# Graph network: convolution, selective state scan, graph attention and top-p attention

A Trainium2 kernel in Tile, and a series of changes to it. Each change is traced through the code, then its result is given.

The kernel runs a graph aggregation layer, a graph convolution whose rows feed a selective state scan, a graph attention layer and a diffused attention with top-p selection. In the scan part the generator `convolve` streams normalized tiles into `hTs`, `head` prepares each chunk's `dt` and `du`, and the main loop takes 16 states per chunk, with `dA` on the scalar engine, the scan and `product` on the vector engine and sums by transposes into PSUM. `gate_input` fills `szs[c]` with the gate projection, which passes through SiLU before `gate` multiplies it by the scan's output; `gated` and `residual` project the result back into `X`. Chunks grow by 1, 2, 3 and then 4 tiles of 128 rows, and most PSUM results share the single `ps` slot of pool `l1p`. Dependencies traced on the tiles and the release of slots order the engines, and `tc.issue_after`, through `chained` and `decaying`, fixes the order of some vector and scalar instructions.

## The inputs

The reference program's inputs, by name, type and shape:

~~~text
x: float32 [3327, 256]
adj: float32 [3327, 3327]
L0_gnn_W: float32 [256, 512]
L1_gnn_gcn_w: float32 [256, 256]
L1_gnn_gcn_b: float32 [256]
L1_gnn_ln_g: float32 [256]
L1_gnn_ln_b: float32 [256]
L1_gnn_w_in: float32 [256, 1024]
L1_gnn_conv_w: float32 [512, 4]
L1_gnn_conv_b: float32 [512]
L1_gnn_w_xp: float32 [512, 48]
L1_gnn_w_dt: float32 [16, 512]
L1_gnn_b_dt: float32 [512]
L1_gnn_A_log: float32 [512, 16]
L1_gnn_D_skip: float32 [512]
L1_gnn_w_out: float32 [512, 256]
L2_gnn_W: float32 [256, 256]
L2_gnn_attn_src: float32 [1, 256]
L2_gnn_attn_dst: float32 [1, 256]
L3_gnn_W1: float32 [64, 256]
L3_gnn_W2: float32 [64, 64]
L3_gnn_W3: float32 [64, 256]
L3_gnn_U1: float32 [2, 256, 256]
L3_gnn_U2: float32 [2, 256, 256]
L3_gnn_ln_g: float32 [256]
L3_gnn_ln_b: float32 [256]
~~~

## The kernel

This version passes the check below. Parts that the changes do not touch are left out, as marked.

~~~python
import math
from contextlib import ExitStack, nullcontext
import concourse.bass as bass
import concourse.tile as tile
from concourse import mybir
from concourse.masks import make_identity
from concourse._compat import with_exitstack
F32 = mybir.dt.float32
BF16 = mybir.dt.bfloat16
I32 = mybir.dt.int32
AF = mybir.ActivationFunctionType
ALU = mybir.AluOpType
AX = mybir.AxisListType
PSUM = bass.MemoryType.PSUM
DRAM = bass.MemoryType.DRAM
P = 128
D = 256
EPS = 1e-5
JH = 13
J0 = 4
JC = 9
WC = 512
DI = 512
NG = DI // P
DS = 16
DTR = 16
DA = 64
BIG = 40.0
TOP_P = 0.9
NEG = -1e30
SEG = 128
RP0, RPT = 6, 6
UNDER = 24.0
HUGE = 1e38
J3 = 5
DL = 1
KC = 416
@with_exitstack
def gnn_kernel(ctx: ExitStack, tc: tile.TileContext, n: int, a: dict, out: bass.AP):
# ... lines 40 to 42 left out
    consts = ctx.enter_context(tc.tile_pool(name="consts", bufs=1))
    keep = ctx.enter_context(tc.tile_pool(name="keep", bufs=1))
    small = ctx.enter_context(tc.tile_pool(name="small", bufs=4))
    ident = consts.tile([P, P], F32, name="ident")
    make_identity(nc, ident)
    eps_t = consts.tile([P, 1], F32, name="eps_t")
    nc.vector.memset(eps_t, EPS)
    rdeg = consts.tile([P, nt], F32, name="rdeg")
    X = keep.tile([P, nt, D], F32, name="X")
    F = keep.tile([P, nt, D + 1], F32, name="F")
    col = keep.tile([P, nt, 2], F32, name="col")
    def load(pool, name):
        t = pool.tile(list(a[name].shape), F32, name=name)
        nc.sync.dma_start(t, a[name])
        return t
    def load_row(pool, name):
        src = a[name]
        t = pool.tile([P, D], F32, name=name)
        nc.sync.dma_start(t, bass.AP(tensor=src.tensor, offset=src.offset, ap=[[0, P], [1, D]]))
        return t
    def rstd_of(dst, var):
        std = small.tile([P, var.shape[1]], F32, name="std")
        nc.scalar.activation(std, var, AF.Sqrt, bias=eps_t)
        nc.vector.reciprocal(dst, std)
    def stats(mv, y, order=lambda x: x):
        st = small.tile([P, 6], F32, name="bnst")
        order(nc.vector.bn_stats(st, y))
        nc.vector.bn_aggr(mv, st)
    def standardize(dst, y, mean, rstd):
        nc.vector.tensor_scalar(dst, y, mean, rstd, op0=ALU.subtract, op1=ALU.mult)
    def layernorm(dst, y):
        mv = small.tile([P, 2], F32, name="mv")
        stats(mv, y)
        rs = small.tile([P, 1], F32, name="rs")
        rstd_of(rs, mv[:, 1:2])
        standardize(dst, y, mv[:, 0:1], rs)
    def transposed(pool, psum, src, name):
        pt = psum.tile([P, D // P, P], F32, name="ps")
        for k in range(D // P):
            nc.tensor.transpose(pt[:, k, :], src[:, k * P:(k + 1) * P], ident)
        t = pool.tile([P, D // P, P], F32, name=name)
        nc.scalar.copy(t, pt)
        return t
    def aggregate(atp, psum, it, rhs, cols, jh=JH, source=None):
        acc = psum.tile([P, cols], F32, name="acc")
        for j0 in range(0, nt, jh):
            m = min(jh, nt - j0)
            if source is not None:
                nc.sync.dma_start(rhs[:, j0:j0 + m, :D], source[:, j0:j0 + m, :])
            at = atp.tile([P, jh, P], F32, name="at")
            nc.sync.dma_start(at[:, :m, :], a["adjT"][it][:, j0:j0 + m, :])
            for j in range(m):
                nc.tensor.matmul(acc, at[:, j, :], rhs[:, j0 + j, :],
                                 start=(j0 + j == 0), stop=(j0 + j == nt - 1))
        return acc
    def attend(pool, psum, w, rhs):
        acc = psum.tile([P, D], F32, name="acc")
        for j0 in range(0, nt, 4):
            m = min(4, nt - j0)
            pt = psum.tile([P, 4, P], F32, name="ps")
            for j in range(m):
                nc.tensor.transpose(pt[:, j, :], w[:, (j0 + j) * P:(j0 + j + 1) * P], ident)
            wt = pool.tile([P, 4, P], F32, name="wt", bufs=3)
# ... lines 106 to 110 left out
    wkq = [keep.tile([P, 2, 2 * DA], F32, name=f"wkq{h}") for h in range(2)]
    def projections(wpool, psum):
# ... lines 113 to 116 left out
        for k in range(2):
            pt = psum.tile([DA, P], F32, name="ps")
            nc.tensor.transpose(pt, w1[:, k, :], ident)
            wt = wpool.tile([DA, P], F32, name=f"w1t{k}")
            nc.scalar.copy(wt, pt)
            pw = psum.tile([P, DA], F32, name="ps")
# ... lines 123 to 125 left out
    with tc.tile_pool(name="l1b", bufs=1) as wpool, tc.tile_pool(name="l1at", bufs=2) as l1at:
        X0 = F[:, :, :D]
        with tc.tile_pool(name="l0", bufs=1) as pool, tc.tile_pool(name="l0w", bufs=2) as work, \
                tc.tile_pool(name="l0at", bufs=4) as atp, \
                tc.tile_pool(name="l0p", bufs=2, space=PSUM) as psum:
            xa = pool.tile([P, nt, D + 1], F32, name="xa")
            nc.vector.memset(xa[:, :, D:], 1.0)
            for it in range(nt):
# ... lines 134 to 138 left out
                xt = work.tile([P, D // P, P], F32, name="xt")
                nc.sync.dma_start(xt, a["xT"][:, :, it * P:(it + 1) * P])
                deg = small.tile([P, 1], F32, name="deg")
                nc.vector.tensor_scalar_add(deg, acc[:, D:D + 1], 1.0)
                nc.vector.reciprocal(rdeg[:, it:it + 1], deg)
                m = work.tile([P, D], F32, name="m")
                nc.vector.tensor_scalar_mul(m, acc[:, :D], rdeg[:, it:it + 1])
                mt = transposed(work, psum, m, "mt")
                po = psum.tile([P, D], F32, name="po")
                for k in range(4):
                    nc.tensor.matmul(po, xt[:, k, :] if k < 2 else mt[:, k - 2, :], w0[:, k, :],
                                     start=(k == 0), stop=(k == 3))
                y = work.tile([P, D], F32, name="y")
# ... lines 152 to 155 left out
        with tc.tile_pool(name="l1aw", bufs=1) as cwork, tc.tile_pool(name="l1c", bufs=2) as ch, \
                tc.tile_pool(name="l1t", bufs=3) as tmp, tc.tile_pool(name="l1s", bufs=2) as work, \
                tc.tile_pool(name="l1y", bufs=1, space=PSUM) as ypsum, \
                tc.tile_pool(name="l1p", bufs=1, space=PSUM) as psum, \
                tc.tile_pool(name="l1a", bufs=2, space=PSUM) as apsum, \
                tc.tile_pool(name="l1d", bufs=1, space=DRAM) as l1d, \
                tc.tile_pool(name="l1q", bufs=1, space=PSUM) as cpsum:
            def scratch():
                return tmp.tile([P, NG, 3 + WC], F32, name="t")
            gw = load(wpool, "gcn_w")
            w_dt = wpool.tile([32 * (NG - 1) + DTR, P + D + P], F32, name="w_dt")
# ... lines 167 to 169 left out
            def by_channel(name):
                t = wpool.tile([P, D // P], F32, name=name)
                nc.sync.dma_start(t, bass.AP(tensor=a[name].tensor, offset=a[name].offset, ap=[[1, P], [P, D // P]]))
                return t
            g1, b1 = by_channel("ln1_g"), by_channel("ln1_b")
            w_in, conv_w, conv_b, b_dt, d_skip, w_out, A = (
                load(wpool, x) for x in ("w_in", "conv_w", "conv_b", "b_dt", "D_skip", "w_out", "A_log"))
            nc.scalar.activation(A, A, AF.Exp)
            nc.vector.tensor_scalar_mul(A, A, -1.0)
            carry = wpool.tile([P, DS, NG], F32, name="carry")
            nc.vector.memset(carry, 0.0)
            last = wpool.tile([P, NG, 3], F32, name="last")
            nc.vector.memset(last, 0.0)
            w_sp = wpool.tile([P, NG, 32 * (NG - 1) + DTR], F32, name="w_sp")
            nc.vector.memset(w_sp, 0.0)
            for g in range(NG):
                nc.sync.dma_start(w_dt[32 * g:32 * g + DTR, :P], a["w_dt"][:, g * P:(g + 1) * P])
                nc.sync.dma_start(w_sp[:, :, 32 * g:32 * g + DTR], a["w_xp"][:, :, :DTR])
# ... lines 188 to 190 left out
            wg = wpool.tile([P, 2, D + 2], F32, name="wg")
# ... lines 192 to 199 left out
            mhalf = wpool.tile([P, 4], F32, name="mhalf")
            nc.vector.memset(mhalf, -0.5)
            ends = []
            while not ends or ends[-1] < npad:
                prev = ends[-1] if ends else 0
                ends.append(min(npad, prev + min(WC, (len(ends) + 1) * P)))
            nch = len(ends)
            starts = [0] + ends[:-1]
            hTs, us, szs, rows_of = {}, {}, {}, {}
            chain, decays = [], []
            def decaying(*x, **k):
                with tc.issue_after(decays[-1].ins) if decays else nullcontext():
                    decays.append(nc.scalar.activation(*x, **k))
            def chained(op, *x, **k):
                with tc.issue_after(chain[-1].ins) if chain else nullcontext():
                    chain.append(op(*x, **k))
            def power(rs, var):
                nc.gpsimd.tensor_scalar(rs, var, EPS, None, op0=ALU.add)
                nc.gpsimd.tensor_tensor(rs, rs, mhalf[:, :var.shape[1]], op=ALU.pow)
            def convolve():
                rest = []
                full = 0
                for it in range(nt):
                    cb = cpsum.tile([P, 2, D], F32, name="cb")
                    acc, tp = cb[:, 0, :], cb[:, 1, :]
                    for j in range(nt):
                        if j % JC == 0:
                            m = min(JC, nt - j)
                            at = l1at.tile([P, JC, P], F32, name="at")
                            nc.sync.dma_start(at[:, :m, :], a["adjT"][it][:, j:j + m, :])
                        nc.tensor.matmul(acc, at[:, j % JC, :], X0[:, j, :], start=(j == 0), stop=(j == nt - 1))
                        if j % JC == JC - 1:
                            if rest:
                                rest.pop(0)()
                            yield full
                    m = cwork.tile([P, D], F32, name="m")
                    nc.scalar.copy(m, acc)
                    if rest:
                        rest.pop(0)()
                    yield full
                    if rest:
                        rest.pop(0)()
                        full += 1
                    for k in range(2):
                        nc.tensor.transpose(tp[:, k * P:(k + 1) * P], m[:, k * P:(k + 1) * P], ident)
                    mt = cwork.tile([P, D], F32, name="m")
# ... lines 246 to 249 left out
                    h = cwork.tile([P, D], F32, name="hn")
                    nc.scalar.activation(h, acc, AF.Relu)
                    rs = small.tile([P, 1], F32, name="rs")
                    nb = small.tile([P, 1], F32, name="nb")
                    def measure(h=h, rs=rs, nb=nb):
                        mv = small.tile([P, 2], F32, name="mv")
                        stats(mv, h)
                        power(rs, mv[:, 1:2])
                        nc.gpsimd.tensor_scalar(nb, mv[:, 0:1], rs, -1.0, op0=ALU.mult, op1=ALU.mult)
                    def norm(h=h, rs=rs, nb=nb):
                        tc.keep_in_program_order(nc.scalar.activation(h, h, AF.Identity, scale=rs, bias=nb))
                    def turn(it=it, h=h):
                        c = next(x for x in range(nch) if it * P < ends[x])
                        i = it * P - starts[c]
                        if i == 0:
                            hTs[c] = ch.tile([P, D // P, WC], F32, name="hT")
                        pt = psum.tile([P, WC], F32, name="ps")
                        for k in range(2):
                            nc.tensor.transpose(pt[:, k * P:(k + 1) * P], h[:, k * P:(k + 1) * P], ident)
                        for k in range(2):
                            nc.scalar.activation(hTs[c][:, k, i:i + P], pt[:, k * P:(k + 1) * P], AF.Identity,
                                                 scale=g1[:, k:k + 1], bias=b1[:, k:k + 1])
                    rest = [measure, lambda: None, norm, turn]
                    while it == 0 and rest:
                        rest.pop(0)()
                    full += it == 0
                    yield full
                for step in rest:
                    step()
                    full += step is turn
                    yield full
            stream = convolve()
            done = 0
            ready, valued = 0, 0
            def pump(steps=1, tiles=0):
                nonlocal done
                while steps > 0 or done < min(tiles, nt):
                    t = next(stream, None)
                    if t is None:
                        return values()
                    done, steps = t, steps - 1
            def values():
# ... lines 292 to 296 left out
                pt = psum.tile([P, WC], F32, name="ps")
                for k in range(2):
                    nc.tensor.transpose(pt[:, k * P:(k + 1) * P], X[:, it, k * P:(k + 1) * P], ident)
                xt = cwork.tile([P, D], F32, name="m")
                nc.scalar.copy(xt, pt[:, :D])
                po = psum.tile([P, WC], F32, name="ps")
# ... lines 303 to 305 left out
                g = F[:, it, D:]
                nc.scalar.activation(g, col[:, it, 0:1], AF.Exp, scale=0.2)
                nc.scalar.mul(F[:, it, :D], po[:, :D], g)
            def project(c, g, w):
                ps = psum.tile([P, WC], F32, name="ps")
                for k in range(2):
                    nc.tensor.matmul(ps[:, :w], w_in[:, k, g * P:(g + 1) * P], hTs[c][:, k, :w],
                                     start=(k == 0), stop=(k == 1))
                return ps[:, :w]
            def head(c):
                w = ends[c] - starts[c]
                xc = scratch()
                nc.gpsimd.tensor_copy(xc[:, :, :3], last)
                u = us[c] = ch.tile([P, NG, WC], F32, name="u", bufs=1)[:, :, :w]
                for g in range(NG + 1):
                    if g < NG:
                        nc.scalar.copy(xc[:, g, 3:3 + w], project(c, g, w))
                        nc.scalar.activation(u[:, g, :], xc[:, g, 0:w], AF.Identity, scale=conv_w[:, g, 0:1],
                                             bias=conv_b[:, g:g + 1])
                    if g:
                        ug = u[:, g - 1, :]
                        for k in range(1, 4):
                            chained(nc.vector.scalar_tensor_tensor, ug, xc[:, g - 1, k:k + w], conv_w[:, g - 1, k:k + 1], ug,
                                    op0=ALU.mult, op1=ALU.add)
                    if g < NG:
                        yield None
                nc.gpsimd.tensor_copy(last, xc[:, :, w:w + 3])
                decaying(u, u, AF.Silu)
                yield None
                ps = psum.tile([P, WC], F32, name="ps")
                for g in range(NG):
                    nc.tensor.matmul(ps[:w_sp.shape[2], :w], w_sp[:, g, :], u[:, g, :],
                                     start=(g == 0), stop=(g == NG - 1))
                left = scratch()[:w_sp.shape[2], 0, :w]
                nc.scalar.copy(left, ps[:w_sp.shape[2], :w])
                bc = rows_of[c] = l1d.tile([2, DS, w], F32, name=f"bc{c}")
                for k in range(2):
                    nc.sync.dma_start(bc[k], left[32 * k + DTR:32 * k + DTR + DS])
                yield None
                v, e = (scratch()[:, :, :w] for _ in range(2))
                for g0 in range(0, NG, 2):
                    pair = [psum.tile([P, WC], F32, name="ps") for _ in range(2)]
                    with tc.high_priority():
                        for g, ps in enumerate(pair, g0):
                            k = slice(32 * g, 32 * g + DTR)
                            nc.tensor.matmul(ps[:, :w], w_dt[k, :P], left[k], start=True, stop=True)
                    for g, ps in enumerate(pair, g0):
                        nc.scalar.activation(v[:, g, :], ps[:, :w], AF.Identity, bias=b_dt[:, g:g + 1])
                        nc.scalar.activation(e[:, g, :], ps[:, :w], AF.Abs, bias=b_dt[:, g:g + 1])
                    yield None
                e1 = scratch()[:, :, :w]
                for g in range(NG):
                    nc.scalar.activation(e[:, g, :], e[:, g, :], AF.Exp, scale=-1.0)
                    nc.scalar.activation(e1[:, g, :], e[:, g, :], AF.Identity, bias=1.0)
                yield None
                chained(nc.vector.scalar_tensor_tensor, e, e1, 1.0, e, op0=ALU.subtract, op1=ALU.subtract)
                decaying(e1, e1, AF.Ln)
                yield None
                chained(nc.vector.tensor_sub, e1, e1, e)
                dt = ch.tile([P, NG, WC], F32, name="dt", bufs=2)[:, :, :w]
                chained(nc.vector.scalar_tensor_tensor, dt, v, 0.0, e1, op0=ALU.max, op1=ALU.add)
                du = ch.tile([P, NG, WC], F32, name="du", bufs=1)[:, :, :w]
                yield None
                chained(nc.vector.tensor_mul, du, dt, u)
                for g in range(NG):
                    nc.scalar.mul(u[:, g, :], u[:, g, :], d_skip[:, g:g + 1])
                yield c, dt, du
            def gate_input(c, i):
                m = us[c].shape[2] // P
                if i == 0:
                    szs[c] = ch.tile([P, WC // P, DI], F32, name="sz", bufs=1)[:, :m, :]
                ps = psum.tile([P, DI], F32, name="ps")
                for k in range(2):
                    nc.tensor.matmul(ps, hTs[c][:, k, i * P:(i + 1) * P], w_in[:, k, DI:],
                                     start=(k == 0), stop=(k == 1))
                nc.scalar.copy(szs[c][:, i, :], ps)
            hs, prods = ([cwork.tile([P, NG, WC], F32, name=f"{x}{i}") for i in range(2)] for x in ("h", "hc"))
            lines = [cwork.tile([P, 2, WC], F32, name=f"row{i}") for i in range(3)]
            def row(k):
                c, s = states[k]
                w = us[c].shape[2]
                r = lines[k % 3][:, :, :w]
                nc.sync.dma_start(r, rows_of[c][None, :, s, :].to_broadcast([P, 2, w]))
                return r
            def decay(k, g):
                c, dt, _ = xs[states[k][0]]
                w = dt.shape[2]
                dA = apsum.tile([P, WC], F32, name="dA")[:, :w]
                decaying(dA, dt[:, g, :], AF.Exp, scale=A[:, g, states[k][1]:states[k][1] + 1])
                return dA
            def feed(k):
                du = xs[states[k][0]][2]
                w = du.shape[2]
                nc.gpsimd.tensor_tensor(hs[k % 2][:, :, :w], du, rows[k][:, 0:1, :].to_broadcast([P, NG, w]), op=ALU.mult)
            def scan(k, g, dA):
                c, s = states[k]
                h = hs[k % 2][:, g, :dA.shape[1]]
                chained(nc.vector.tensor_tensor_scan, h, dA, h, initial=carry[:, s, g:g + 1] if c else 0.0,
                        op0=ALU.mult, op1=ALU.add)
            def product(k):
                h, r = hs[k % 2], rows.pop(k)
                w = r.shape[2]
                g = prods[k % 2][:, :, :w]
                chained(nc.vector.tensor_mul, g, h[:, :, :w], r[:, 1:2, :].to_broadcast([P, NG, w]))
                return g
            def add_up(ys, h, first=False, last=False):
                for i, y in enumerate(ys):
                    for g in range(NG):
                        nc.tensor.matmul(y[:, g * P:(g + 1) * P], h[:, g, i * P:(i + 1) * P], ident, is_transpose=True,
                                         start=(first and g == 0), stop=(last and g == NG - 1))
            def gate(c, ys):
                for i, y in enumerate(ys):
                    nc.vector.tensor_mul(szs[c][:, i, :], y, szs[c][:, i, :])
            def gated(c, i):
                pt = psum.tile([P, NG, P], F32, name="ps")
                for g in range(NG):
                    nc.tensor.transpose(pt[:, g, :], szs[c][:, i, g * P:(g + 1) * P], ident)
                gt = tmp.tile([P, NG, P], F32, name="gt", bufs=1)
                nc.scalar.copy(gt, pt)
                return gt
            def residual(c, i, gt):
                it = starts[c] // P + i
                po = psum.tile([P, WC], F32, name="ps")[:, :D]
                for g in range(NG):
                    nc.tensor.matmul(po, gt[:, g, :], w_out[:, g, :], start=(g == 0), stop=(g == NG - 1))
                nc.vector.tensor_add(X[:, it, :], X0[:, it, :], po)
            def back(c):
                m = szs[c].shape[1]
                mv = small.tile([P, WC // P, 2], F32, name="mvc")
                for i in range(m):
                    residual(c, i, gated(c, i))
                    stats(mv[:, i, :], X[:, starts[c] // P + i, :])
                rs = small.tile([P, WC // P], F32, name="rsc")
                power(rs[:, :m], mv[:, :m, 1])
                nb = small.tile([P, WC // P], F32, name="nbc")
                nc.gpsimd.tensor_tensor(nb[:, :m], mv[:, :m, 0], rs[:, :m], op=ALU.mult)
                nc.gpsimd.tensor_scalar(nb[:, :m], nb[:, :m], -1.0, None, op0=ALU.mult)
                yield
                for i in range(m):
                    it = starts[c] // P + i
                    x = nc.scalar.activation(X[:, it, :], X[:, it, :], AF.Identity, scale=rs[:, i:i + 1], bias=nb[:, i:i + 1])
                    if i == 0:
                        tc.keep_in_program_order(x)
                nonlocal ready
                ready = ends[c] // P
                yield
            pump(tiles=ends[0] // P)
            xs = {}
            for i, x in enumerate(head(0)):
                if i % 2:
                    pump()
            xs[0] = x
            states = [(c, s) for c in range(nch) for s in range(DS)]
            rows = {k: row(k) for k in range(2)}
            for k in range(2):
                feed(k)
            dAs = [decay(0, g) for g in range(2)]
            ys = ahead = None
            for k, (c, s) in enumerate(states):
                w = us[c].shape[2]
                if k + 2 < len(states):
                    rows[k + 2] = row(k + 2)
                for g in range(NG):
                    scan(k, g, dAs.pop(0))
                    if g < 2:
                        dAs.append(decay(k, g + 2))
                    elif k + 1 < len(states):
                        dAs.append(decay(k + 1, g - 2))
                with tc.high_priority():
                    nc.scalar.copy(carry[:, s, :], hs[k % 2][:, :, w - 1])
                if s == 7:
                    decaying(szs[c], szs[c], AF.Silu)
                if DS - 13 <= s < DS - 1 and c + 1 < nch:
                    if s == DS - 13:
                        pump(steps=0, tiles=ends[c + 1] // P)
                        ahead = head(c + 1)
                    xs[c + 1] = next(ahead)
                h = product(k)
                if k + 2 < len(states):
                    feed(k + 2)
                if s == 0:
                    if c:
                        gate(c - 1, ys)
                    ys = [ypsum.tile([P, DI], F32, name=f"y{i}") for i in range(w // P)]
# ... lines 490 to 497 left out
                if c or s % 4 < 3:
                    pump()
            gate(nch - 1, ys)
            m = us[nch - 1].shape[2] // P
            for i in range(m):
                it = starts[nch - 1] // P + i
                residual(nch - 1, i, gated(nch - 1, i))
                mv = small.tile([P, 2], F32, name="mv")
                stats(mv, X[:, it, :])
                rs, nb = (small.tile([P, 1], F32, name=x) for x in ("rs", "nb"))
                power(rs, mv[:, 1:2])
                nc.gpsimd.tensor_scalar(nb, mv[:, 0:1], rs, -1.0, op0=ALU.mult, op1=ALU.mult)
                nc.scalar.activation(X[:, it, :], X[:, it, :], AF.Identity, scale=rs, bias=nb)
                while valued < ready:
                    values()
                ready = it + 1
            while valued < nt:
                values()
    half = nt // 2 * P
    nseg = npad // SEG
    with tc.tile_pool(name="l3", bufs=1) as pool, tc.tile_pool(name="l3d", bufs=1, space=DRAM) as dram:
        kT = [pool.tile([2 * DA, half], F32, name=f"kT{p}") for p in range(2)]
        qd = [dram.tile([nt, 2 * DA, P], F32, name=f"qd{p}") for p in range(2)]
        mhalf = pool.tile([P, 1], F32, name="mhalf")
        nc.vector.memset(mhalf, -0.5)
        def power(rs, mv):
            nc.gpsimd.tensor_scalar(rs, mv[:, 1:2], EPS, None, op0=ALU.add)
            nc.gpsimd.tensor_tensor(rs, rs, mhalf, op=ALU.pow)
        def key_and_query(work, ps, p, it, xt):
            h, j = divmod(it * P, half)
            for k in range(2):
                nc.tensor.matmul(ps, wkq[h][:, k, :], xt[:, k, :], start=(k == 0), stop=(k == 1))
            key, query = (slice(x * DA, (x + 1) * DA) for x in (h, 1 - h))
            nc.scalar.copy(kT[p][key, j:j + P], ps[key, :])
            q = work.tile([2 * DA, P], F32, name="q")
            nc.scalar.copy(q[query, :], ps[query, :])
            for x in (0, DA):
                nc.sync.dma_start(qd[p][it, x:x + DA, :], q[query, :])
        def layer2_any():
            with tc.tile_pool(name="l2", bufs=1) as pool, tc.tile_pool(name="l2w", bufs=2) as work, \
                    tc.tile_pool(name="l2p", bufs=3, space=PSUM) as psum:
                wg = load(pool, "gat_w")
                asr, ads = (load_row(pool, x) for x in ("attn_src", "attn_dst"))
                H = F[:, :, :D]
                src = pool.tile([P, npad], F32, name="src")
                mv_all = pool.tile([P, nt, 2], F32, name="mv_all")
                rs_all = pool.tile([P, nt], F32, name="rs_all")
                for it in range(nt):
                    xt = transposed(work, psum, X[:, it, :], "xt")
                    po = psum.tile([P, D], F32, name="acc")
# ... lines 548 to 550 left out
                    for k, v in enumerate((asr, ads)):
                        scr = work.tile([P, D], F32, name="scr")
                        nc.vector.scalar_tensor_tensor(scr, H[:, it, :], 1.0, v, op0=ALU.mult, op1=ALU.mult,
                                                       accum_out=col[:, it, k:k + 1])
                for j0 in range(0, nt, 4):
                    m = min(4, nt - j0)
                    pt = psum.tile([P, 4, P], F32, name="ps")
                    for j in range(m):
                        nc.tensor.transpose(pt[:, j, :], col[:, j0 + j, 0:1].to_broadcast([P, P]), ident)
                    nc.scalar.copy(src[:, j0 * P:(j0 + m) * P], pt[:, :m, :].rearrange("p a b -> p (a b)"))
                for it in range(nt):
                    ad = work.tile([P, n], F32, name="ad", bufs=1)
                    nc.sync.dma_start(ad, a["adj"][it * P:(it + 1) * P, :])
                    s = work.tile([P, npad], F32, name="s")
# ... lines 565 to 570 left out
                    neg = small.tile([P, 1], F32, name="neg")
# ... lines 572 to 574 left out
                    den = small.tile([P, 1], F32, name="den")
# ... lines 576 to 579 left out
                    o = work.tile([P, D], F32, name="o")
                    nc.vector.tensor_scalar_mul(o, acc, den)
                    ex = work.tile([P, D], F32, name="ex")
# ... lines 583 to 590 left out
                for it in range(nt):
                    xt = transposed(work, psum, X[:, it, :], "xt")
                    key_and_query(work, psum.tile([P, P], F32, name="ps"), 0, it, xt)
        with tc.tile_pool(name="l2c", bufs=1) as cpool:
            fit = cpool.tile([1, 1], I32, name="fit")
            ats = [cpool.tile([P, min(JH, nt - j0), P], F32, name=f"at{j0}") for j0 in range(0, nt, JH)]
            for k, at in enumerate(ats):
                nc.sync.dma_start(at, a["adjT"][0][:, k * JH:k * JH + at.shape[1], :])
            with tc.tile_pool(name="l2a", bufs=1) as wpool, \
                    tc.tile_pool(name="l2p", bufs=3, space=PSUM) as psum:
                big = wpool.tile([P, nt, 2], F32, name="big")
                nc.scalar.activation(big, col, AF.Abs)
                m = wpool.tile([P, 2], F32, name="m")
                nc.vector.reduce_max(m, big.rearrange("p t k -> p k t"), axis=AX.X)
                pm = psum.tile([2, P], F32, name="ps")
                nc.tensor.transpose(pm, m, ident)
                m2 = wpool.tile([2, 1], F32, name="m2")
                nc.vector.reduce_max(m2, pm, axis=AX.X)
                one = wpool.tile([2, 1], F32, name="one")
                nc.vector.memset(one, 1.0)
                ps = psum.tile([1, 1], F32, name="ps")
                nc.tensor.matmul(ps, m2, one, start=True, stop=True)
                f = wpool.tile([1, 1], F32, name="f")
                nc.vector.tensor_scalar(f, ps, BIG, None, op0=ALU.is_le)
                nc.vector.tensor_copy(fit, f)
                q = cpool.tile([P, nt], F32, name="q")
                nc.scalar.activation(q, col[:, :, 0], AF.Exp, scale=0.8)
                eps = cpool.tile([P, nt], F32, name="eps")
                nc.scalar.activation(eps, col[:, :, 1], AF.Exp, scale=-1.0)
                nc.vector.tensor_scalar_mul(eps, eps, 1e-8)
                r = cpool.tile([P, npad], F32, name="r")
                for j0 in range(0, nt, 4):
                    m = min(4, nt - j0)
                    pt = psum.tile([P, 4, P], F32, name="ps")
# ... lines 625 to 628 left out
            def layer2():
                with tc.tile_pool(name="l2", bufs=1) as pool, tc.tile_pool(name="l2w", bufs=2) as work, \
                        tc.tile_pool(name="l2at", bufs=4) as atp, \
                        tc.tile_pool(name="l2p", bufs=3, space=PSUM) as psum:
                    def project(it):
                        xt = transposed(work, psum, X[:, it, :], "xt")
                        key_and_query(work, psum.tile([P, P], F32, name="ps"), 0, it, xt)
                    for it in range(nt):
                        acc = psum.tile([P, D + 1], F32, name="acc")
                        for j0 in range(0, nt, JH):
                            m = min(JH, nt - j0)
                            if it:
                                at = atp.tile([P, JH, P], F32, name="at")
# ... lines 642 to 644 left out
                            w = work.tile([P, JH, P], F32, name="w", bufs=1)
# ... lines 646 to 655 left out
                        den = small.tile([P, 1], F32, name="den")
                        nc.vector.tensor_add(den, acc[:, D:], eps[:, it:it + 1])
                        nc.vector.reciprocal(den, den)
                        ex = work.tile([P, D], F32, name="ex")
                        nc.vector.tensor_scalar(ex, acc[:, :D], den, 0.0, op0=ALU.mult, op1=ALU.min)
                        nc.scalar.activation(ex, ex, AF.Exp)
                        o = work.tile([P, D], F32, name="o")
# ... lines 663 to 665 left out
                        mv = small.tile([P, 2], F32, name="mv")
                        stats(mv, o)
                        rs = small.tile([P, 1], F32, name="rs")
# ... lines 669 to 675 left out
        sd = dram.tile([nt, P, D], F32, name="sd")
        u1, u2 = (load(pool, x) for x in ("U1", "U2"))
        g3, b3 = (load_row(pool, x) for x in ("ln3_g", "ln3_b"))
        factors = pool.tile([P, 4], F32, name="factors")
        for k, x in enumerate((-0.5, -1.0, 0.3, 1.5)):
            nc.vector.memset(factors[:, k:k + 1], x)
        ones = pool.tile([P, 8 * max(RP0, RPT)], F32, name="ones")
        nc.vector.memset(ones, 1.0)
        count = pool.tile([P, 8], F32, name="count")
        for k in range(8):
            nc.vector.memset(count[:, k:k + 1], k)
        valid = pool.tile([P, 1], F32, name="valid")
# ... lines 688 to 692 left out
        Y = F[:, :, :D]
        G = pool.tile([P, nt, D], F32, name="G")
        tots, vs, kepts = ([pool.tile([P, nt], F32, name=f"{x}{p}") for p in range(2)] for x in ("tot", "v", "kept"))
        here = tc.keep_in_program_order
        def in_order(op):
            return lambda *x, **k: tc.keep_in_program_order(op(*x, **k))
        def scores(work, psum, p, q, e):
# ... lines 700 to 703 left out
            for c0 in range(0, half, KC):
                pl = psum.tile([P, 2, 512], F32, name="sc", bufs=1)
# ... lines 706 to 720 left out
        def aggregated(atp, psum, it, rhs, each=J3):
            acc = psum.tile([P, D], F32, name="acc")
            for j0 in range(0, nt, J3):
                m = min(J3, nt - j0)
                at = atp.tile([P, J3, P], F32, name="at")
                nc.sync.dma_start(at[:, :m, :], a["adjT"][it][:, j0:j0 + m, :])
                for j in range(m):
                    nc.tensor.matmul(acc, at[:, j, :], rhs[:, j0 + j, :],
                                     start=(j0 + j == 0), stop=(j0 + j == nt - 1))
                    if (j0 + j) % each == each - 1 or j0 + j == nt - 1:
                        yield None
            yield acc
        def diffused(work, atp, psum, p, it, out, each=J3):
            rd = rdeg[:, it:it + 1]
            t = work.tile([P, D], F32, name="t")
            nc.gpsimd.tensor_scalar(t, (Y if p else X)[:, it, :], rd, None, op0=ALU.mult)
            if p:
                s = work.tile([P, D], F32, name="s")
# ... lines 739 to 743 left out
            d = work.tile([P, D], F32, name="xf", bufs=DL + 2)
            nc.vector.scalar_tensor_tensor(d, acc, rd, t, op0=ALU.mult, op1=ALU.add)
            out.append(d)
        def attended(work, psum, e, rhs, tp=2, copy=nc.scalar.copy):
            acc = psum.tile([P, D], F32, name="acc")
            for j0 in range(0, nt, 4):
                m = min(4, nt - j0)
                pt = psum.tile([P, 4, P], F32, name="tp", bufs=tp)
                for j in range(m):
                    nc.tensor.transpose(pt[:, j, :], e[:, (j0 + j) * P:(j0 + j + 1) * P], ident)
                wt = work.tile([P, 4, P], F32, name="wt", bufs=3)
# ... lines 755 to 760 left out
        def last_of(steps):
            *_, x = steps
            return x
        def segment_tops(cand, z, m=nseg):
            for s in range(m):
                nc.vector.max(cand[:, s * 8:(s + 1) * 8], z[:, s * SEG:(s + 1) * SEG])
        def candidates(work):
            return work.tile([P, nseg * 8], F32, name="cand")
        def ranked(work, cand, rounds):
            top = work.tile([P, 8 * rounds], F32, name="top")
            rest = work.tile([P, nseg * 8], F32, name="rest", bufs=1)
            for r in range(rounds):
                left = rest if r else cand
                nc.vector.max(top[:, r * 8:(r + 1) * 8], left)
                if r + 1 < rounds:
                    nc.vector.match_replace(rest, top[:, r * 8:(r + 1) * 8], left, NEG)
            return top
        def crossing(work, v, top, base, lim, add=ALU.add, reached=ALU.is_ge):
            k = top.shape[1]
            cs = work.tile([P, k], F32, name="cs", bufs=1)
            nc.vector.tensor_tensor_scan(cs, ones[:, :k], top, initial=base, op0=ALU.mult, op1=add)
            over = work.tile([P, k], F32, name="over", bufs=1)
            nc.vector.scalar_tensor_tensor(over, cs, lim, top, op0=reached, op1=ALU.mult)
            nc.vector.reduce_max(v, over, axis=AX.X)
            return cs
        def t1(sm, name, w=1):
            return sm.tile([P, w], F32, name=name)
        def limit(sm, total):
            lim = t1(sm, "lim")
            nc.vector.tensor_scalar_mul(lim, total, TOP_P)
            return lim
        def search_short(work, sm, e, total, v, kept):
            cand = candidates(work)
            segment_tops(cand, e)
            top = ranked(work, cand, RP0)
            neg = t1(sm, "neg")
            nc.vector.tensor_scalar_mul(neg, top[:, 0:1], -1.0)
            nc.scalar.activation(e, e, AF.Exp, bias=neg, accum_out=total)
            nc.scalar.activation(top, top, AF.Exp, bias=neg)
            crossing(work, v, top, 0.0, limit(sm, total))
            nc.vector.scalar_tensor_tensor(e, e, v, e, op0=ALU.is_ge, op1=ALU.mult, accum_out=kept)
            yield
        junks = [None]
        bound = [None]
        def search_long(work, sm, e, total, v, kept, halves=False):
            def t(name):
                return t1(sm, name)
# ... lines 808 to 810 left out
            junk = junks[0] = junks[0] or work.tile([P, npad], BF16, name="junk", bufs=1)
# ... lines 812 to 871 left out
            for h, r in enumerate((rest, base)):
                part = e[:, h * half:(h + 1) * half]
                z = work.tile([P, half], F32, name="z", bufs=1)
# ... lines 875 to 893 left out
            drops = sm.tile([P, 2, 8], F32, name="drop")
# ... lines 895 to 912 left out
        def normalizer(sm, kept, total):
            f = t1(sm, "f")
            nc.vector.scalar_tensor_tensor(f, total, 1e-12, kept, op0=ALU.mult, op1=ALU.max)
            nc.vector.reciprocal(f, f)
            return f
        def first(work, psum, it, acc, f, xf):
            xa = work.tile([P, D], F32, name="h")
            nc.scalar.mul(xa, acc, f)
            yield
            pt = psum.tile([P, 4, P], F32, name="pj")
# ... lines 923 to 925 left out
            xt = work.tile([P, 4, P], F32, name="xt", bufs=1)
            nc.vector.tensor_copy(xt, pt)
            yield
            ps = psum.tile([P, 2, D], F32, name="pj")
            pg = psum.tile([P, 2, D], F32, name="pj")
# ... lines 931 to 939 left out
            s = work.tile([P, D], F32, name="s")
# ... lines 941 to 946 left out
        def second(work, psum, it, acc, f, xf):
            h = work.tile([P, D], F32, name="h")
            nc.vector.scalar_tensor_tensor(h, acc, f, xf, op0=ALU.mult, op1=ALU.add)
            xb = work.tile([P, D], F32, name="t")
            nc.gpsimd.tensor_tensor(xb, X[:, it, :], b3, op=ALU.add)
            mv = small.tile([P, 2], F32, name="mv")
            stats(mv, h)
            rs = small.tile([P, 1], F32, name="rs")
# ... lines 955 to 960 left out
            mv = small.tile([P, 2], F32, name="mv")
            stats(mv, h, here)
            rs = small.tile([P, 1], F32, name="rs")
            power(rs, mv)
            yield
            nb = small.tile([P, 1], F32, name="nb")
# ... lines 967 to 971 left out
        def unresolved(sm, psum, p):
            tol = 4e-6
            tot, v, kept = tots[p], vs[p], kepts[p]
            a, f1, f2 = (sm.tile([P, nt], F32, name=x, bufs=1) for x in ("fa", "f1", "f2"))
# ... lines 976 to 983 left out
            pf = psum.tile([1, nt], F32, name="acc")
            nc.tensor.matmul(pf, ones[:, 0:1], f1, start=True, stop=True)
            fl = pool.tile([1, nt + 1], F32, name=f"fl{p}")
# ... lines 987 to 989 left out
        def both(*parts):
            parts = list(parts)
            while parts:
                parts = [x for x in parts if next(x, parts) is not parts]
        with tc.tile_pool(name="l3w", bufs=2) as work, tc.tile_pool(name="l3s", bufs=4) as sm, \
                tc.tile_pool(name="l3at", bufs=3) as atp:
            def start(p, t, es, searches, search):
                q = work.tile([2 * DA, P], F32, name="q")
                nc.sync.dma_start(q, qd[p][t])
                es[t] = work.tile([P, npad], F32, name="e", bufs=4)
                searches[t] = search(work, sm, es[t], *(x[p][:, t:t + 1] for x in (tots, vs, kepts)),
                                     **({"halves": True} if p and t == nt - 1 else {}))
                return scores(work, psum, p, q, es[t])
            with tc.tile_pool(name="l3p", bufs=2, space=PSUM) as psum:
# ... lines 1004 to 1028 left out
            with tc.tile_pool(name="l3q", bufs=3, space=PSUM) as psum:
# ... lines 1030 to 1032 left out
                    def search(t):
                        if 0 <= t < nt:
                            next(searches[t])
# ... lines 1036 to 1042 left out
                    def slot(products, looks, pair=False):
                        if pair:
                            next(logits, None)
                        for _ in range(products * len(more)):
                            next(spread, None)
                        if pair:
                            next(logits, None)
                        next(values, None)
                        search(looks)
# ... lines 1052 to 1084 left out
            fi0 = pool.tile([1, nt + 1], I32, name="fi0")
            fi1 = pool.tile([1, nt + 1], I32, name="fi1")
# ... lines 1087 to 1089 left out
        def top_p(work, sm, pw, e, total):
            lim = limit(sm, total)
            junk = work.tile([P, n], BF16, name="junk", bufs=1)
            c, d, mass = (t1(sm, x) for x in ("c", "d", "mass"))
            nc.vector.memset(c, 2.0 ** -7)
            def over():
                nc.vector.scalar_tensor_tensor(junk, e, c, e, op0=ALU.is_ge, op1=ALU.mult, accum_out=mass)
# ... lines 1097 to 1114 left out
            r = work.tile([P, n], F32, name="rank", bufs=1)
# ... lines 1116 to 1121 left out
        def again(p, it):
            with tc.tile_pool(name="l3w", bufs=2) as work, tc.tile_pool(name="l3s", bufs=1) as sm, \
                    tc.tile_pool(name="l3at", bufs=2) as atp, tc.tile_pool(name="l3p", bufs=2, space=PSUM) as psum:
# ... lines 1125 to 1127 left out
                q = work.tile([2 * DA, P], F32, name="q")
                nc.sync.dma_start(q, qd[p][it])
                e = work.tile([P, npad], F32, name="e", bufs=1)
# ... lines 1131 to 1147 left out
def kernel(**inputs):
# ... lines 1149 to 1155 left out
    def rows(w):
        return w.reshape(w.shape[0] // P, P, *w.shape[1:]).swapaxes(0, 1)
# ... lines 1158 to 1192 left out
    aps = {
        k: nc.dram_tensor(f"in_{k}", v.shape, mybir.dt.from_np(v.dtype), kind="ExternalInput").ap()
        for k, v in arrays.items()
    }
    out = nc.dram_tensor("out", (n, D), F32, kind="ExternalOutput").ap()
# ... lines 1198 to 1202 left out
~~~

## The check

Each version is built for the chip and then run in the instruction-level simulator with its race detector on. The run must end, and the outputs must be finite and agree with the reference within bounds. A version can fail by a data race (a PSUM bank conflict among them), a semaphore race, a deadlock, NaN or inf, wrong values, a read of memory that it has not written, or a refusal by the build. The simulator fills memory that was never written with NaN and refuses most reads of bytes that still belong to an earlier tile. Tile gives a tile its slot at its first write; tiles of one tag take their slots in the order in which the code first writes them, while other ready work may be reordered; a deadlock over slots is found when the kernel is built.

## Change 1, to the kernel above

~~~diff
--- before.py
+++ after.py
@@ -234,12 +234,11 @@
                             yield full
                     m = cwork.tile([P, D], F32, name="m")
                     nc.scalar.copy(m, acc)
-                    if rest:
-                        rest.pop(0)()
+                    while rest:
+                        step = rest.pop(0)
+                        step()
+                        full += step is turn
                     yield full
-                    if rest:
-                        rest.pop(0)()
-                        full += 1
                     for k in range(2):
                         nc.tensor.transpose(tp[:, k * P:(k + 1) * P], m[:, k * P:(k + 1) * P], ident)
                     mt = cwork.tile([P, D], F32, name="m")
@@ -269,7 +268,7 @@
                         for k in range(2):
                             nc.scalar.activation(hTs[c][:, k, i:i + P], pt[:, k * P:(k + 1) * P], AF.Identity,
                                                  scale=g1[:, k:k + 1], bias=b1[:, k:k + 1])
-                    rest = [measure, lambda: None, norm, turn]
+                    rest = [lambda: None, measure, lambda: None, norm, turn]
                     while it == 0 and rest:
                         rest.pop(0)()
                     full += it == 0
~~~

The change puts an empty step in front of `measure` in `rest`, and runs all the remaining steps together after the copy of `acc` into `m`. Two things are to be checked: whether `full` counts each `turn` exactly once, after its slice of `hTs` is written, and whether `norm`, held in program order, and `turn` can get their inputs and `ps` slots at the new position.

The old code adds to `full` after the pop behind the `yield`, which is `turn` only if two pops fall in the `j` loop. In the new list of five, those two take the empty step and `measure`, and `while rest` takes the empty step, `norm` and `turn`. There `turn` still names the previous tile's function, since this tile's `def turn` stands below, so `step is turn` holds once, after the call that wrote `hTs[c]`. Tile 0 enters with an empty `rest`, runs its own steps at once and adds `it == 0`; the last tile is counted in the closing `for`.

`norm` reads `h`, `rs` and `nb`, all written by earlier code, so program order holds it behind nothing that needs it. `turn` fills one `ps` tile with two transposes and two activations empty it, with no `yield` between, so the single slot returns. Those activations need `hT`, which has two slots: with four yields per tile kept, the first `turn` of chunk c + 2 comes no earlier than state 6, after the last `gate_input(c, 3)` at state 5.

Verdict: it passes the check.

Result: the version passed the check.

## Change 2, to the kernel above

~~~diff
--- before.py
+++ after.py
@@ -206,10 +206,8 @@
             nch = len(ends)
             starts = [0] + ends[:-1]
             hTs, us, szs, rows_of = {}, {}, {}, {}
-            chain, decays = [], []
-            def decaying(*x, **k):
-                with tc.issue_after(decays[-1].ins) if decays else nullcontext():
-                    decays.append(nc.scalar.activation(*x, **k))
+            pin = lambda x: x
+            chain = []
             def chained(op, *x, **k):
                 with tc.issue_after(chain[-1].ins) if chain else nullcontext():
                     chain.append(op(*x, **k))
@@ -325,13 +323,14 @@
                     if g:
                         ug = u[:, g - 1, :]
                         for k in range(1, 4):
-                            chained(nc.vector.scalar_tensor_tensor, ug, xc[:, g - 1, k:k + w], conv_w[:, g - 1, k:k + 1], ug,
-                                    op0=ALU.mult, op1=ALU.add)
+                            (nc.vector.scalar_tensor_tensor(ug, xc[:, g - 1, k:k + w], conv_w[:, g - 1, k:k + 1],
+                                                               ug, op0=ALU.mult, op1=ALU.add))
                     if g < NG:
                         yield None
                 nc.gpsimd.tensor_copy(last, xc[:, :, w:w + 3])
-                decaying(u, u, AF.Silu)
                 yield None
+                for g in range(NG):
+                    nc.scalar.activation(u[:, g, :], u[:, g, :], AF.Silu)
                 ps = psum.tile([P, WC], F32, name="ps")
                 for g in range(NG):
                     nc.tensor.matmul(ps[:w_sp.shape[2], :w], w_sp[:, g, :], u[:, g, :],
@@ -358,15 +357,16 @@
                     nc.scalar.activation(e[:, g, :], e[:, g, :], AF.Exp, scale=-1.0)
                     nc.scalar.activation(e1[:, g, :], e[:, g, :], AF.Identity, bias=1.0)
                 yield None
-                chained(nc.vector.scalar_tensor_tensor, e, e1, 1.0, e, op0=ALU.subtract, op1=ALU.subtract)
-                decaying(e1, e1, AF.Ln)
+                (nc.vector.scalar_tensor_tensor(e, e1, 1.0, e, op0=ALU.subtract, op1=ALU.subtract))
                 yield None
-                chained(nc.vector.tensor_sub, e1, e1, e)
+                for g in range(NG):
+                    nc.scalar.activation(e1[:, g, :], e1[:, g, :], AF.Ln)
+                yield None
+                (nc.vector.tensor_sub(e1, e1, e))
                 dt = ch.tile([P, NG, WC], F32, name="dt", bufs=2)[:, :, :w]
-                chained(nc.vector.scalar_tensor_tensor, dt, v, 0.0, e1, op0=ALU.max, op1=ALU.add)
+                (nc.vector.scalar_tensor_tensor(dt, v, 0.0, e1, op0=ALU.max, op1=ALU.add))
                 du = ch.tile([P, NG, WC], F32, name="du", bufs=1)[:, :, :w]
-                yield None
-                chained(nc.vector.tensor_mul, du, dt, u)
+                (nc.vector.tensor_mul(du, dt, u))
                 for g in range(NG):
                     nc.scalar.mul(u[:, g, :], u[:, g, :], d_skip[:, g:g + 1])
                 yield c, dt, du
@@ -391,7 +391,9 @@
                 c, dt, _ = xs[states[k][0]]
                 w = dt.shape[2]
                 dA = apsum.tile([P, WC], F32, name="dA")[:, :w]
-                decaying(dA, dt[:, g, :], AF.Exp, scale=A[:, g, states[k][1]:states[k][1] + 1])
+                with tc.issue_after(decays[-1].ins) if decays else nullcontext():
+                    decays.append(nc.scalar.activation(dA, dt[:, g, :], AF.Exp,
+                                                       scale=A[:, g, states[k][1]:states[k][1] + 1]))
                 return dA
             def feed(k):
                 du = xs[states[k][0]][2]
@@ -450,7 +452,7 @@
                 ready = ends[c] // P
                 yield
             pump(tiles=ends[0] // P)
-            xs = {}
+            xs, decays = {}, []
             for i, x in enumerate(head(0)):
                 if i % 2:
                     pump()
@@ -473,8 +475,6 @@
                         dAs.append(decay(k + 1, g - 2))
                 with tc.high_priority():
                     nc.scalar.copy(carry[:, s, :], hs[k % 2][:, :, w - 1])
-                if s == 7:
-                    decaying(szs[c], szs[c], AF.Silu)
                 if DS - 13 <= s < DS - 1 and c + 1 < nch:
                     if s == DS - 13:
                         pump(steps=0, tiles=ends[c + 1] // P)
@@ -495,6 +495,9 @@
                     next(tail)
                 if 2 <= s < 2 + w // P:
                     gate_input(c, s - 2)
+                if s == 8:
+                    for i in range(w // P):
+                        nc.scalar.activation(szs[c][:, i, :], szs[c][:, i, :], AF.Silu)
                 if c or s % 4 < 3:
                     pump()
             gate(nch - 1, ys)
~~~

The change limits `decays` to the `dA` activations and `chained` to scans and products, splits the SiLU and `Ln` activations by group or row, and moves some `head` yields. Two things are to be checked: whether `head` yields its `c, dt, du` on the last `next(ahead)` of a chunk, and whether slots and data dependencies alone order the operations that lost their `issue_after` edges.

`head` now yields four times in its `g` loop, once after the copy into `last`, once after the `bc` DMAs, twice in the `g0` loop, and once each after the `AF.Exp` loop, the subtraction into `e` and the `AF.Ln` loop, then with `c, dt, du`: 12 in all. `next(ahead)` runs at states 3 to 14, also 12 times, so `xs[c + 1]` holds the triple before `feed(k + 2)` reads it at state 14 and `decay` at state 15.

The three updates of `ug` work in place, and each SiLU reads its group after them. `Ln` overwrites `e1` after the subtraction has read it; `tensor_sub`, `dt` and `du` follow by read-after-write. Of the three `t` slots, `xc` is read for the last time before `e` is written, and `left` before `e1`. The one `du` slot is past chunk c's last `feed`, at state 13.

Rows of `szs[c]` filled at states 2 to 5 pass through SiLU once, at state 8. No freed operation waits for later code.

Verdict: it passes the check.

Result: the version passed the check.

## Change 3, on top of change 2

~~~diff
--- before.py
+++ after.py
@@ -362,11 +362,11 @@
                 for g in range(NG):
                     nc.scalar.activation(e1[:, g, :], e1[:, g, :], AF.Ln)
                 yield None
-                (nc.vector.tensor_sub(e1, e1, e))
+                pin(nc.vector.tensor_sub(e1, e1, e))
                 dt = ch.tile([P, NG, WC], F32, name="dt", bufs=2)[:, :, :w]
-                (nc.vector.scalar_tensor_tensor(dt, v, 0.0, e1, op0=ALU.max, op1=ALU.add))
+                pin(nc.vector.scalar_tensor_tensor(dt, v, 0.0, e1, op0=ALU.max, op1=ALU.add))
                 du = ch.tile([P, NG, WC], F32, name="du", bufs=1)[:, :, :w]
-                (nc.vector.tensor_mul(du, dt, u))
+                pin(nc.vector.tensor_mul(du, dt, u))
                 for g in range(NG):
                     nc.scalar.mul(u[:, g, :], u[:, g, :], d_skip[:, g:g + 1])
                 yield c, dt, du
@@ -391,9 +391,8 @@
                 c, dt, _ = xs[states[k][0]]
                 w = dt.shape[2]
                 dA = apsum.tile([P, WC], F32, name="dA")[:, :w]
-                with tc.issue_after(decays[-1].ins) if decays else nullcontext():
-                    decays.append(nc.scalar.activation(dA, dt[:, g, :], AF.Exp,
-                                                       scale=A[:, g, states[k][1]:states[k][1] + 1]))
+                with tc.high_priority():
+                    nc.scalar.activation(dA, dt[:, g, :], AF.Exp, scale=A[:, g, states[k][1]:states[k][1] + 1])
                 return dA
             def feed(k):
                 du = xs[states[k][0]][2]
~~~

The change issues the `dA` activations under `tc.high_priority()` instead of `tc.issue_after`, and wraps three vector operations of `head` in `pin`, which returns its argument. Two things are to be checked: whether the two `dA` slots are filled and released in the order of the `chained` scans, and whether the three wrapped operations need any order beyond their data dependencies.

Pool `l1a` has bufs=2. The code calls `decay(0, 0)` and `decay(0, 1)`, then one `decay` after each `scan` but the last two, and tiles of one tag are first written in that order whatever their priority. Each `dA` has one writer and one reader, the scan that gets it from `dAs.pop(0)`. The third waits for the first scan, the fourth for the second, and `chained` issues the scans in the same order. A scan needs its own `dA`, a slice of `hs` fed earlier and the `carry` of the chunk before, all written by earlier code, so the slots keep turning over. `decays` stays empty and unread.

`pin = lambda x: x` receives an instruction already issued and adds no edge. `tensor_sub` reads `e1` after the four `Ln` writes, the `dt` operation reads that `e1`, and the multiplication reads that `dt`, so two read-after-write links order the three. `nc.scalar.mul` overwrites `u` only after `du` has read it. The `du` slot is past its last `feed` at state 13, and `dt` has two slots, so no further order is needed.

Verdict: it passes the check.

Result: the version passed the check.

## Change 4, on top of change 3

~~~diff
--- before.py
+++ after.py
@@ -206,11 +206,7 @@
             nch = len(ends)
             starts = [0] + ends[:-1]
             hTs, us, szs, rows_of = {}, {}, {}, {}
-            pin = lambda x: x
-            chain = []
-            def chained(op, *x, **k):
-                with tc.issue_after(chain[-1].ins) if chain else nullcontext():
-                    chain.append(op(*x, **k))
+            pin = tc.keep_in_program_order
             def power(rs, var):
                 nc.gpsimd.tensor_scalar(rs, var, EPS, None, op0=ALU.add)
                 nc.gpsimd.tensor_tensor(rs, rs, mhalf[:, :var.shape[1]], op=ALU.pow)
@@ -323,7 +319,7 @@
                     if g:
                         ug = u[:, g - 1, :]
                         for k in range(1, 4):
-                            (nc.vector.scalar_tensor_tensor(ug, xc[:, g - 1, k:k + w], conv_w[:, g - 1, k:k + 1],
+                            pin(nc.vector.scalar_tensor_tensor(ug, xc[:, g - 1, k:k + w], conv_w[:, g - 1, k:k + 1],
                                                                ug, op0=ALU.mult, op1=ALU.add))
                     if g < NG:
                         yield None
@@ -357,7 +353,7 @@
                     nc.scalar.activation(e[:, g, :], e[:, g, :], AF.Exp, scale=-1.0)
                     nc.scalar.activation(e1[:, g, :], e[:, g, :], AF.Identity, bias=1.0)
                 yield None
-                (nc.vector.scalar_tensor_tensor(e, e1, 1.0, e, op0=ALU.subtract, op1=ALU.subtract))
+                pin(nc.vector.scalar_tensor_tensor(e, e1, 1.0, e, op0=ALU.subtract, op1=ALU.subtract))
                 yield None
                 for g in range(NG):
                     nc.scalar.activation(e1[:, g, :], e1[:, g, :], AF.Ln)
@@ -391,8 +387,9 @@
                 c, dt, _ = xs[states[k][0]]
                 w = dt.shape[2]
                 dA = apsum.tile([P, WC], F32, name="dA")[:, :w]
-                with tc.high_priority():
-                    nc.scalar.activation(dA, dt[:, g, :], AF.Exp, scale=A[:, g, states[k][1]:states[k][1] + 1])
+                with tc.issue_after(decays[-1].ins) if decays else nullcontext():
+                    decays.append(nc.scalar.activation(dA, dt[:, g, :], AF.Exp,
+                                                       scale=A[:, g, states[k][1]:states[k][1] + 1]))
                 return dA
             def feed(k):
                 du = xs[states[k][0]][2]
@@ -401,13 +398,13 @@
             def scan(k, g, dA):
                 c, s = states[k]
                 h = hs[k % 2][:, g, :dA.shape[1]]
-                chained(nc.vector.tensor_tensor_scan, h, dA, h, initial=carry[:, s, g:g + 1] if c else 0.0,
-                        op0=ALU.mult, op1=ALU.add)
+                pin(nc.vector.tensor_tensor_scan(h, dA, h, initial=carry[:, s, g:g + 1] if c else 0.0,
+                                                 op0=ALU.mult, op1=ALU.add))
             def product(k):
                 h, r = hs[k % 2], rows.pop(k)
                 w = r.shape[2]
                 g = prods[k % 2][:, :, :w]
-                chained(nc.vector.tensor_mul, g, h[:, :, :w], r[:, 1:2, :].to_broadcast([P, NG, w]))
+                pin(nc.vector.tensor_mul(g, h[:, :, :w], r[:, 1:2, :].to_broadcast([P, NG, w])))
                 return g
             def add_up(ys, h, first=False, last=False):
                 for i, y in enumerate(ys):
@@ -433,8 +430,10 @@
             def back(c):
                 m = szs[c].shape[1]
                 mv = small.tile([P, WC // P, 2], F32, name="mvc")
+                ahead = gated(c, 0)
                 for i in range(m):
-                    residual(c, i, gated(c, i))
+                    gt, ahead = ahead, gated(c, i + 1) if i + 1 < m else None
+                    residual(c, i, gt)
                     stats(mv[:, i, :], X[:, starts[c] // P + i, :])
                 rs = small.tile([P, WC // P], F32, name="rsc")
                 power(rs[:, :m], mv[:, :m, 1])
@@ -501,9 +500,11 @@
                     pump()
             gate(nch - 1, ys)
             m = us[nch - 1].shape[2] // P
+            ahead = gated(nch - 1, 0)
             for i in range(m):
                 it = starts[nch - 1] // P + i
-                residual(nch - 1, i, gated(nch - 1, i))
+                gt, ahead = ahead, gated(nch - 1, i + 1) if i + 1 < m else None
+                residual(nch - 1, i, gt)
                 mv = small.tile([P, 2], F32, name="mv")
                 stats(mv, X[:, it, :])
                 rs, nb = (small.tile([P, 1], F32, name=x) for x in ("rs", "nb"))
~~~

The change makes `pin` `tc.keep_in_program_order`, uses it in place of `chained`, restores `issue_after` on `decays`, and calls `gated` one tile ahead in `back` and the final loop. Two things are to be checked: whether the pinned vector operations can all run in program order, and whether `gt` and `ps` have slots for `gated` of the next tile before `residual` of the current one.

Every operation in `pin` reads what earlier code writes: the `ug` updates read `xc` and `u`, those on `e`, `e1`, `dt` and `du` read earlier steps of `head`, a scan reads a `dA` that `decay` issued before it, and `product` reads its state's scans. Each `decay` that must wait for a slot also stands after the scan that frees it. Program order asks for nothing later and closes no circle by itself.

`gt` has bufs=1 and `ps` of `l1p` has one slot. Chunk 1 has two tiles, so `back` now issues `gated(1, 0)`, `gated(1, 1)`, `residual(1, 0)`. The second `gated` takes the `ps` slot, freed only by its copy into `gt`. That copy waits for the first `gt`, freed only by the matmuls of `residual(1, 0)`. Their `po` waits for the `ps` slot. The circle is closed.

The `nc.vector.tensor_add` of `residual` then waits for `po`, and the later scans, pinned in program order behind it, keep both `dA` slots. The final loop has the same order, but `back` meets it at an earlier chunk, and the build deadlocks there.

Verdict: it deadlocks.

Result: the version deadlocked.

~~~text
DeadlockException: Deadlock detected!
Tile dA_3505 (needed by I-3506, InstActivation from kernel.py::391) is waiting for a slot of tag 'dA' (without tag= or offset=, a tile's tag is its name) of pool 'l1a' (bufs=2); all of that tag's slots are held by dA_3416, dA_3419.
Tile ps_3468 (needed by I-3469, InstMatmult from kernel.py::428) is waiting for a slot of tag 'ps' (without tag= or offset=, a tile's tag is its name) of pool 'l1p' (bufs=1); all of that tag's slots are held by ps_3461.
Tile gt_3466 (needed by I-3467, InstTensorCopy from kernel.py::422) is waiting for a slot of tag 'gt' (without tag= or offset=, a tile's tag is its name) of pool 'l1t' (bufs=1); all of that tag's slots are held by gt_3459.
[cut]
~~~

## Change 5, on top of change 2

~~~diff
--- before.py
+++ after.py
@@ -408,7 +408,7 @@
                 h, r = hs[k % 2], rows.pop(k)
                 w = r.shape[2]
                 g = prods[k % 2][:, :, :w]
-                chained(nc.vector.tensor_mul, g, h[:, :, :w], r[:, 1:2, :].to_broadcast([P, NG, w]))
+                pin(nc.vector.tensor_mul(g, h[:, :, :w], r[:, 1:2, :].to_broadcast([P, NG, w])))
                 return g
             def add_up(ys, h, first=False, last=False):
                 for i, y in enumerate(ys):
@@ -434,8 +434,10 @@
             def back(c):
                 m = szs[c].shape[1]
                 mv = small.tile([P, WC // P, 2], F32, name="mvc")
+                ahead = gated(c, 0)
                 for i in range(m):
-                    residual(c, i, gated(c, i))
+                    gt, ahead = ahead, gated(c, i + 1) if i + 1 < m else None
+                    residual(c, i, gt)
                     stats(mv[:, i, :], X[:, starts[c] // P + i, :])
                 rs = small.tile([P, WC // P], F32, name="rsc")
                 power(rs[:, :m], mv[:, :m, 1])
~~~

The change issues the multiplication in `product` through the identity `pin` instead of `chained`, and makes `back` call `gated` one tile ahead of `residual`. Two things are to be checked: whether `gt` and `ps` slots can be released in the new order of `gated` and `residual`, and whether data dependencies alone keep `product` right against the scans into `hs` and the reads of `prods`.

Each call of `gated` uses one `ps` tile for four transposes and one `gt` tile for the copy, and each `residual` uses one `ps` tile, `po`, for four matmuls that read `gt`. There is one slot of `ps` in `l1p` and one of `gt`. Chunk 1 has m = 2, so `back` issues `gated(1, 0)`, `gated(1, 1)` and only then `residual(1, 0)`.

After the first call `gt` is full and `ps` is free. The second call's transposes occupy `ps`, and their copy waits for `gt`. `gt` is released by the matmuls of `residual(1, 0)`, whose `po` comes after those transposes in the tag's order and waits for `ps`. `ps` is released by the waiting copy. Each of the three needs another one first, so the build deadlocks.

`product` without `chained` still reads `hs[k % 2]` after the four scans that wrote it, `feed(k + 2)` overwrites `hs[k % 2]` only after that read, and a later write of `prods[k % 2]` waits for the readers of the older product. That place holds by data dependencies, and the slots decide.

Verdict: it deadlocks.

Result: the version deadlocked.

~~~text
DeadlockException: Deadlock detected!
Tile ps_3468 (needed by I-3469, InstMatmult from kernel.py::432) is waiting for a slot of tag 'ps' (without tag= or offset=, a tile's tag is its name) of pool 'l1p' (bufs=1); all of that tag's slots are held by ps_3461.
Tile gt_3466 (needed by I-3467, InstTensorCopy from kernel.py::426) is waiting for a slot of tag 'gt' (without tag= or offset=, a tile's tag is its name) of pool 'l1t' (bufs=1); all of that tag's slots are held by gt_3459.
Tile cb_3633 (needed by I-3636, InstMatmult from kernel.py::228) is waiting for a slot of tag 'cb' (without tag= or offset=, a tile's tag is its name) of pool 'l1q' (bufs=1); all of that tag's slots are held by cb_3389.
[cut]
~~~

## Change 6, to the kernel above

~~~diff
--- before.py
+++ after.py
@@ -495,13 +495,18 @@
                     next(tail)
                 if 2 <= s < 2 + w // P:
                     gate_input(c, s - 2)
+                if s == 8:
+                    for i in range(w // P):
+                        nc.scalar.activation(szs[c][:, i, :], szs[c][:, i, :], AF.Silu)
                 if c or s % 4 < 3:
                     pump()
             gate(nch - 1, ys)
             m = us[nch - 1].shape[2] // P
+            ahead = gated(nch - 1, 0)
             for i in range(m):
                 it = starts[nch - 1] // P + i
-                residual(nch - 1, i, gated(nch - 1, i))
+                gt, ahead = ahead, gated(nch - 1, i + 1) if i + 1 < m else None
+                residual(nch - 1, i, gt)
                 mv = small.tile([P, 2], F32, name="mv")
                 stats(mv, X[:, it, :])
                 rs, nb = (small.tile([P, 1], F32, name=x) for x in ("rs", "nb"))
~~~

The change adds a loop at state 8 that applies `AF.Silu` to the rows of `szs[c]`, and calls `gated` one tile ahead of `residual` in the final loop. Two things are to be checked: whether `szs[c]` has had SiLU applied exactly once when `gate` reads it, and whether `gt` and `ps` have slots for the next `gated` before the current `residual` is done.

`gate_input` fills the rows of `szs[c]` at states 2 to 5, and `decaying(szs[c], szs[c], AF.Silu)` at state 7 covers all of them. The added loop at state 8 reads and writes the same rows again, so `gate` would get silu(silu(z)): 0.4935 for z = 1 in place of 0.7311. That is a fault in the values and shows only when the kernel runs; slots are settled earlier, in the build.

`key_and_query` indexes the two `wkq` with `divmod(it * P, half)`, so `nt` is even. Chunks end at 1, 3, 6, 10, 14 tiles and so on, so past the first six tiles the last chunk has m of 2 or 4. The final loop then issues `gated` for tile 0, `gated` for tile 1, `residual` for tile 0. The second `gated` holds the only `ps` slot until its copy into `gt`; that copy waits for the only `gt` slot, which the matmuls of `residual` must free; their `po` waits for `ps`. The circle closes, so the build deadlocks before any value is computed.

Verdict: it deadlocks.

Result: the version deadlocked.

~~~text
DeadlockException: Deadlock detected!
Tile ps_8681 (needed by I-8682, InstMatmult from kernel.py::430) is waiting for a slot of tag 'ps' (without tag= or offset=, a tile's tag is its name) of pool 'l1p' (bufs=1); all of that tag's slots are held by ps_8674.
Tile gt_8679 (needed by I-8680, InstTensorCopy from kernel.py::424) is waiting for a slot of tag 'gt' (without tag= or offset=, a tile's tag is its name) of pool 'l1t' (bufs=1); all of that tag's slots are held by gt_8672.
If the tiles on a line above must be live at the same time, raise bufs= for their tag or give some of them another tag.
  line 1203, in kernel: with tile.TileContext(nc) as tc:
~~~
